# A change to a kernel

A Trainium2 kernel in raw Bass. Each change is traced through the code before it is run; then its result is given, and at the end why.

## The inputs

The reference program's inputs, by name, type and shape:

~~~text
L0_attn_a_out: float32 [2, 2048, 128]
L0_attn_a_W_write: float32 [128, 128]
L0_attn_a_W_read: float32 [128, 128]
L0_attn_a_W_beta: float32 [8, 128]
L0_attn_a_decay: float32 [8]
L0_attn_b_Wk: float32 [128, 128]
L0_attn_b_Wv: float32 [128, 128]
L0_attn_b_Wo: float32 [128, 128]
L0_attn_b_freqs: float32 [128]
L0_ffn_gate_w: float32 [128, 8]
L0_ffn_dense_1_w: float32 [8, 512, 128]
L0_ffn_dense_1_b: float32 [8, 512]
L0_ffn_dense_2_w: float32 [8, 128, 256]
L0_ffn_dense_2_b: float32 [8, 128]
~~~

## The kernel

This version passes the check below. Parts that the changes do not touch are left out, as marked.

~~~python
import math
from contextlib import ExitStack
import concourse.bass as bass
from concourse import mybir
F32 = mybir.dt.float32
F32R = mybir.dt.float32r
I32 = mybir.dt.int32
U32 = mybir.dt.uint32
ALU = mybir.AluOpType
ACT = mybir.ActivationFunctionType
AX = mybir.AxisListType.X
P = 128
B, T, D = 2, 2048, 128
H, DH = 8, 16
C = 16
NC = T // C
NT = T // P
CPT = P // C
TILES = B * NT
E, F, TOPK = 8, 256, 2
# ... lines 21 to 33 left out
def build(nc, x, w_write, w_read, w_beta, decay, w_k, w_v, w_o, freqs, gate_w, w1, b1, w2, b2, out):
    SMALL = 16640
    WT = SMALL + 8192
    XRES = WT + 26688
# ... lines 38 to 45 stand in the diff
            size *= n
        offset = cursor[area]
        cursor[area] += (size + 31) // 32 * 32
        assert cursor[area] <= limit[area], (area, name)
        return nc.alloc_sbuf_tensor_at(name, shape, dt, offset=offset)
    ctx = ExitStack()
    with ctx:
        sems = {}
        def sem(name):
            if name not in sems:
                sems[name] = ctx.enter_context(nc.semaphore(name))
            return sems[name]
        bank = [ctx.enter_context(nc.psum_tensor(f"bank{i}", [P, 512], F32)) for i in range(8)]
        ident = sb("small", "ident", [P, P])
        head_mask = sb("small", "head_mask", [P, H, DH])
        pair_mask = sb("small", "pair_mask", [P, 2, DH])
        rep = sb("small", "rep", [P, DH])
        gamma_rep = sb("small", "gamma_rep", [P, DH])
        decay_rows = sb("small", "decay_rows", [P, H])
        soft = sb("small", "soft", [P, H])
        steps = sb("small", "steps", [P, 2 * C + 1], I32)
        steps_f = sb("small", "steps_f", [P, 2 * C + 1])
        power = sb("small", "power", [P, 2 * C + 1, H])
        neg_power = sb("small", "neg_power", [P, C + 1, H])
        soft_col = sb("small", "soft_col", [P, H])
        gamma_col = sb("small", "gamma_col", [P, 1])
        wait_holder = sb("small", "wait_holder", [P, 1])
        freq_col = sb("small", "freq_col", [P, 1])
        iota8_i = sb("small", "iota8_i", [P, E], I32)
        iota8 = sb("small", "iota8", [P, E])
        half = sb("small", "half", [P, GT])
        b1_col = sb("small", "b1_col", [P, E, FC, 2])
        b1v_col = sb("small", "b1v_col", [P, E, FC])
        b2_rows = sb("small", "b2_rows", [E, D])
        gate_sb = sb("small", "gate_sb", [D, E])
        stat = sb("small", "stat", [P, TILES, 6])
        mean = sb("small", "mean", [P, TILES])
        dev = sb("small", "dev", [P, TILES])
        sumsq = sb("small", "sumsq", [P, TILES])
        var = sb("small", "var", [P, TILES])
        rstd = sb("small", "rstd", [P, TILES])
        w1t = sb("wt", "w1t", [D, E * FC * 2, P])
        w2t = sb("wt", "w2t", [P, E * FC, D])
        wsmall = sb("wt", "wsmall", [D, 4, D])
        w_write_t, w_read_t, w_v_t, w_o_t = (wsmall[:, i, :] for i in range(4))
        w_beta_t = sb("wt", "w_beta_t", [D, H])
        xres = sb("xres", "xres", [P, TILES, D])
        vk = sb("l2", "vk", [P, B, NC, 2, DH])
        pk = sb("l2", "pk", [P, B, NC, 2, DH])
        tt = sb("l2", "tt", [P, B, NC, C])
        rq = sb("l2", "rq", [P, B, NC, C])
        cursor["nat"] += 65536
        w1n = sb("nat", "w1n", [P, E * FC * 2, D])
        w2n = sb("nat", "w2n", [D, E * FC, P])
        wn = sb("nat", "wn", [D, 4, D])
        wbn = sb("nat", "wbn", [H, D])
        xc = [sb("chunk", f"xc{b}", [NC, C + 1, D]) for b in range(B)]
        sq = sb("chunk", "sq", [NC, C + 1, D])
        tri = sb("chunk", "tri", [NC, C, H, C])
        att = sb("chunk", "att", [NC, C, H, C])
        ca = sb("chunk", "ca", [NC, C, P])
        cb = sb("chunk", "cb", [NC, C, P])
        diag = sb("chunk", "diag", [NC, 2, C, H])
        diag_n = sb("chunk", "diag_n", [NC, C, H])
        beta = sb("chunk", "beta", [NC, C, H])
        bgam = sb("chunk", "bgam", [NC, C, H])
        s17 = sb("chunk", "s17", [NC, C + 1])
# ... lines 113 to 118 stand in the diff
        qt = [sb("expand", f"qt{b}", [P, CPT, C]) for b in range(B)]
        mt = [sb("expand", f"mt{b}", [P, CPT, DH]) for b in range(B)]
        state = [sb("expand", f"state{b}", [P, CPT + 1, DH]) for b in range(B)]
        ot = [sb("expand", f"ot{b}", [P, P]) for b in range(B)]
        vk_tile = [sb("expand", f"vk_tile{b}", [P, CPT, 2, DH]) for b in range(B)]
        pk_tile = [sb("expand", f"pk_tile{b}", [P, CPT, 2, DH]) for b in range(B)]
        p_tile = [sb("expand", f"p_tile{b}", [P, CPT, 2, DH]) for b in range(B)]
        w1_hi = sb("split", "w1_hi", [D, E * FC * 2, P], F32R)
        w1_lo = sb("split", "w1_lo", [D, E * FC * 2, P], F32R)
        cos_t = sb("trig", "cos_t", [D, T])
        sin_t = sb("trig", "sin_t", [D, T])
        ang = sb("trig", "ang", [D, T])
        turn = sb("trig", "turn", [D, T])
        position = sb("turn", "position", [D, T], I32)
        hrow = sb("ffn", "hrow", [P, GT, D])
        ht = [sb("ffn", f"ht{i}", [D, GW]) for i in range(2)]
        ht_hi = [sb("ffn", f"ht_hi{i}", [D, GW], F32R) for i in range(2)]
        ht_lo = [sb("ffn", f"ht_lo{i}", [D, GW], F32R) for i in range(2)]
        gates = sb("ffn", "gates", [P, GT, E])
        top = sb("ffn", "top", [P, GT, 8])
        topi = sb("ffn", "topi", [P, GT, 8], U32)
        topf = sb("ffn", "topf", [P, GT, 8])
        gap = sb("ffn", "gap", [P, 2, GT])
        wsel = sb("ffn", "wsel", [P, 2, GT])
        hot = sb("ffn", "hot", [P, 2, GT, E])
        wrow = [sb("ffn", f"wrow{i}", [P, GT, E]) for i in range(2)]
        wtr = sb("ffn", "wtr", [E, GW])
        vact = [sb("ffn", f"vact{i}", [P, GW]) for i in range(2)]
        gs = [sb("ffn", f"gs{i}", [P, GW]) for i in range(2)]
        hmid = [[sb("ffn", f"hmid{i}{c}", [P, GW]) for c in range(FC)] for i in range(2)]
        htr = sb("ffn", "htr", [D, GW])
        hrow_r = sb("ffn", "hrow_r", [P, GT, D])
        ones_row = sb("ffn", "ones_row", [D, GW])
        vc = sb("ffn", "vc", [D, 2, GW])
        trace = sb("ffn", "trace", [D, 2, GW])
        carry = sb("ffn", "carry", [D, 2])
        keep = sb("ffn", "keep", [D, GROUPS])
        back = sb("ffn", "back", [D, 2, GW])
        retr = sb("ffn", "retr", [D, GW])
# ... lines 158 to 160 left out
        def diagonal(tensor, shift, rows):
            return bass.AP(tensor, shift * H * C, [[C * H * C, NC], [H * C + 1, rows], [C, H]])
        def over_pair(operand):
            return operand.unsqueeze(2).to_broadcast([P, CPT, 2, DH])
        def over_width(scale, n):
            return scale.unsqueeze(3).to_broadcast([P, n, H, DH])
        mask = pair_mask[:, :, :].unsqueeze(1).to_broadcast([P, CPT, 2, DH])
        ORDER = ("v", "kb", "kd", "r", "p", "t")
        UNITS = 4 * len(ORDER)
        L2_BANK = (6, 7)
        def l2_source(kind, i):
            if kind in ("p", "t"):
                return {"p": att, "t": tri}[kind][:, i, :, :].rearrange("p h j -> p (h j)")
            return {"v": cb, "kb": ca, "kd": cb, "r": ca}[kind][:, i, :]
        def l2_dest(unit):
            b, kind, q = unit // UNITS, ORDER[unit % UNITS // 4], unit % 4
            dest = {"v": vk[:, b, :, 0, :], "kb": vk[:, b, :, 1, :], "p": pk[:, b, :, 0, :], "kd": pk[:, b, :, 1, :],
                    "t": tt[:, b, :, :], "r": rq[:, b, :, :]}[kind]
# ... lines 179 to 184 stand in the diff
        def unit_after(t, b, ahead):
            return t + (b + ahead) // B, (b + ahead) % B
        def exists(t):
            return not isinstance(t, int) or 0 <= t < NT
        def run_slots(engine, slot):
# ... lines 190 to 192 left out
            with engine.Fori(1, NT - 2) as t:
# ... lines 194 to 226 left out
        def _(sp):
            for b in range(B):
                sp.dma_start(xc[b][:, 1:C + 1, :], x_chunk[b]).then_inc(sem("x_loaded"), 16)
                sp.dma_start(xc[b][1:NC, 0, :], x_chunk[b, 0:NC - 1, C - 1, :]).then_inc(sem("x_loaded"), 16)
            sp.dma_start(xres[:, :, :], x_tile).then_inc(sem("xres_loaded"), 16)
            sp.dma_start(b1_col[:, :, :, :].rearrange("p e c k -> p (e c) k"),
                         b1.rearrange("e (c p k) -> p (e c) k", c=FC, k=2)).then_inc(sem("small_loaded"), 16)
            sp.dma_start(b2_rows[:, :], b2).then_inc(sem("small_loaded"), 16)
            sp.dma_start(gate_sb[:, :], gate_w).then_inc(sem("small_loaded"), 16)
# ... lines 236 to 247 stand in the diff
                    sp.wait_ge(sem(f"o_mm{b}"), t + 1)
                    sp.dma_start(p_tile[b][:, :, :, :], pk[:, b, bass.ds(t * CPT, CPT), :, :]).then_inc(sem(f"p_tile{b}"), 16)
            unrolled_slots(slot)
            with sp.Fori(0, GROUPS) as g:
                sp.wait_ge(sem("added"), g * E + (GROUPS + 1) * E + 1)
                sp.dma_start(out_tile[:, bass.ds(g * GT, GT), :],
                             xres[:, bass.ds(g * GT, GT), :]).then_inc(sem("stored"), 16)
            sp.wait_ge(sem("stored"), 16 * GROUPS)
        @block.gpsimd
        def _(pool):
# ... lines 258 to 266 left out
            pool.affine_select(out=head_mask[:, :, :], in_=head_mask[:, :, :], compare_op=ALU.is_ge, fill=0.0,
                               base=0, pattern=[[-DH, H], [0, DH]], channel_multiplier=1).then_inc(sem("mask_low"), 1)
            pool.wait_ge(sem("mask_low"), 1)
            pool.affine_select(out=head_mask[:, :, :], in_=head_mask[:, :, :], compare_op=ALU.is_ge, fill=0.0,
                               base=DH - 1, pattern=[[DH, H], [0, DH]], channel_multiplier=-1).then_inc(sem("head_mask"), 1)
            pool.iota(steps[:, 0:C + 1], pattern=[[1, C + 1]], base=0, channel_multiplier=0).then_inc(sem("iotas"), 1)
# ... lines 273 to 278 stand in the diff
                pool.memset(att[:, :, :, :], 0.0).then_inc(sem("att_zero"), 1)
                pool.memset(tri[:, :, :, :], 0.0).then_inc(sem("tri_zero"), 1)
# ... lines 281 to 288 stand in the diff
                    pool.wait_ge(sem("diag"), C * b + delta)
                    if delta < C:
                        low = rows - 1
                        if delta > 1:
                            pool.wait_ge(sem("tri_diag"), (C - 1) * b + delta - 1)
                        pool.tensor_tensor(diag_n[:, 0:low, :], g[:, 0:low, :],
                                           neg_power[:, delta:delta + 1, :].to_broadcast([NC, low, H]),
                                           ALU.mult).then_inc(sem("diag_n"), 1)
                        pool.wait_ge(sem("diag_n"), (C - 1) * b + delta)
                        pool.tensor_tensor(diagonal(tri, delta, low), diag_n[:, 0:low, :], beta[:, delta:C, :],
                                           ALU.mult).then_inc(sem("tri_diag"), 1)
# ... lines 300 to 305 stand in the diff
                               ALU.mult).then_inc(sem("res_scaled"), 1)
            pool.wait_ge(sem("res_scaled"), 1)
            pool.tensor_tensor(xres[:, :, :], xres[:, :, :], mean[:, :].unsqueeze(2).to_broadcast(wide),
                               ALU.add).then_inc(sem("res_ready"), 1)
            pool.wait_ge(sem("l2_even"), B * UNITS // 2)
            pool.wait_ge(sem("l2_odd"), B * UNITS // 2)
            def slot(t, b):
                (t1, b1), (t3, b3) = unit_after(t, b, 1), unit_after(t, b, 3)
                if exists(t1):
# ... lines 315 to 321 stand in the diff
                if exists(t1):
# ... lines 323 to 329 stand in the diff
            run_slots(pool, slot)
            def inverse_deviation(k):
                pool.wait_ge(sem("ln_var"), k + 1)
                pool.tensor_tensor(rstd[:, 0:GT], var[:, 0:GT], half[:, :], ALU.pow).then_inc(sem("ln_rstd"), 1)
            def first():
# ... lines 335 to 351 left out
        def _(act):
            for name in ("v", "s", "wtr", "uw0", "uw1", "state0", "state1"):
                act.sem_inc(sem(name), 1)
            act.dma_start(decay_rows[:, :], decay.rearrange("(a h) -> a h", a=1).to_broadcast([P, H])).then_inc(sem("decay_loaded"), 16)
# ... lines 356 to 368 left out
            act.wait_ge(sem("soft_col"), 1)
            act.activation(gamma_col[:, :], soft_col[:, 0:1], ACT.Exp, scale=-float(C)).then_inc(sem("gamma_col"), 1)
            act.wait_ge(sem("wsmall_mm"), 1)
# ... lines 372 to 386 stand in the diff
                                   ACT.Copy).then_inc(sem("hx"), 1)
                act.wait_ge(sem("beta_mm"), b + 1)
                act.activation(beta[:, :, :].rearrange("p i h -> p (i h)"), bank[4][:, 0:C * H],
                               ACT.Sigmoid).then_inc(sem("beta"), 1)
                if b == 0:
                    for g, (_, dest, at) in enumerate(W_GROUPS):
                        act.wait_ge(sem("w_mm"), g + 1)
# ... lines 394 to 402 stand in the diff
                t2 = unit_after(t, b, 2)[0]
                before = unit_after(t, b, -2)[0]
                for n in range(CPT):
                    if exists(t):
                        act.wait_ge(sem(f"state_mm{b}"), t * CPT + n + 2)
                        act.activation(state[b][:, n + 1, :], bank[4 + n % 2][:, n * DH:(n + 1) * DH],
                                       ACT.Copy).then_inc(sem(f"state{b}"), 1)
# ... lines 410 to 416 stand in the diff
                                   ACT.Copy).then_inc(sem(f"uw{b}"), 1)
            run_slots(act, slot)
            act.wait_ge(sem("angles"), 1)
            act.activation(sin_t[:, :], sin_t[:, :], ACT.Sin).then_inc(sem("trig"), 1)
            act.activation(cos_t[:, :], cos_t[:, :], ACT.Sin).then_inc(sem("trig"), 1)
            def columns(k, i):
                act.wait_ge(sem("ht_mm"), k)
                act.activation(ht_hi[i][:, :], bank[0][:, :], ACT.Copy).then_inc(sem("ht_hi"), 1)
                act.activation(ht[i][:, :], bank[0][:, :], ACT.Copy).then_inc(sem("ht"), 1)
# ... lines 426 to 428 left out
            def first():
                columns(1, 0)
                softmax(0)
            def group(g, i, rotor, last):
                for n in range(UP):
                    e, c, k = n // FC, n % FC, n % 2
                    if n == 1:
                        act.wait_ge(sem("wt_mm"), g + 1)
                        act.activation(wtr[:, :], bank[1][0:E, :], ACT.Copy).then_inc(sem("wtr"), 1)
                    if n == 4 and rotor:
                        act.wait_ge(sem("ht_mm"), rotor_k(g))
                        act.activation(htr[:, :], bank[0][:, :], ACT.Copy).then_inc(sem("ht"), 1)
# ... lines 441 to 452 left out
        def _(pe):
            for name in ("down", "bt_y_mm", "uw_mm0", "uw_mm1", "qm_mm0", "qm_mm1", "state_mm0", "state_mm1", "o_mm0", "o_mm1"):
# ... lines 455 to 457 left out
            for i in range(4):
                mm = pe.transpose(bank[5][:, i * P:(i + 1) * P], wn[:, i, :], ident[:, :])
            mm.then_inc(sem("wsmall_mm"), 1)
# ... lines 461 to 467 stand in the diff
                        pe.wait_ge(sem("v_src"), 4 * b)
                    for i in range(4 * q, 4 * q + 4):
                        mm = pe.transpose(bank[q][:, i % 4 * P:(i % 4 + 1) * P], xc[b][:, i + 1, :], ident[:, :])
                    mm.then_inc(sem("hx_mm"), 1)
                for q in range(4):
                    pe.wait_ge(sem("hx"), 4 * b + q + 1)
                    for i in range(4 * q, 4 * q + 4):
                        mm = pe.matmul(bank[q][:, i % 4 * P:(i % 4 + 1) * P], ca[:, i, :], w_write_t, start=True, stop=True)
                    mm.then_inc(sem("v_mm"), 1)
                for i in range(C):
                    mm = pe.matmul(bank[4][:, i * H:(i + 1) * H], ca[:, i, :], w_beta_t[:, :], start=True, stop=True)
                mm.then_inc(sem("beta_mm"), 1)
                if b == 0:
                    pe.wait_ge(sem("w1_loaded"), 16)
                    pe.wait_ge(sem("w2_loaded"), 16)
                    for g, (src, _, at) in enumerate(W_GROUPS):
# ... lines 484 to 486 left out
                            pe.wait_ge(sem("w_evac"), g)
                        for m in range(4):
                            mm = pe.transpose(bank[W_BANK[g % 2]][:, m * P:(m + 1) * P], src[:, at + m, :], ident[:, :])
# ... lines 490 to 495 stand in the diff
                        pe.wait_ge(sem("diag_used"), C * (b + 1))
                    elif kind == "t":
                        pe.wait_ge(sem("row_added"), (C - 2) * (b + 1))
                    else:
                        pe.wait_ge(sem(f"{kind}_src"), b + 1)
                    if unit >= 2:
                        pe.wait_ge(sem("l2_odd" if unit % 2 else "l2_even"), unit // 2)
                    for i in range(4 * q, 4 * q + 4):
                        mm = pe.transpose(bank[L2_BANK[unit % 2]][:, i % 4 * P:(i % 4 + 1) * P], l2_source(kind, i), ident[:, :])
# ... lines 505 to 515 stand in the diff
                    pe.wait_ge(sem(f"vk_tile{b}"), 16 * (t + 1))
                    pe.wait_ge(sem(f"uw{b}"), t + 1)
                for n in range(lo, hi):
                    mm = product(bank[b][:, n * 32:n * 32 + 32], ex[b]["t"][:, n, :, :],
                                 vk_tile[b][:, n, :, :].rearrange("p k d -> p (k d)"))
                if hi == CPT:
                    mm.then_inc(sem(f"uw_mm{b}"), 1)
            def qm_products(t, b, lo, hi):
                if lo == 0:
                    pe.wait_ge(sem(f"ex_w{b}"), t + 1)
                    pe.wait_ge(sem(f"pk_tile{b}"), 16 * (t + 1))
                    pe.wait_ge(sem(f"qt{b}"), t + 1)
                for n in range(lo, hi):
                    mm = product(bank[2 + b][:, n * 32:n * 32 + 32], ex[b]["w"][:, n, :, :],
                                 pk_tile[b][:, n, :, :].rearrange("p k d -> p (k d)"))
                if hi == CPT:
                    mm.then_inc(sem(f"qm_mm{b}"), 1)
            def state_step(t, b, n):
# ... lines 534 to 543 stand in the diff
                else:
                    pe.wait_ge(sem(f"state{b}"), t * CPT + n + 1)
                product(dest, ex[b]["m"][:, n, :, :], state[b][:, n, :], start=False).then_inc(sem(f"state_mm{b}"), 1)
            def o_products(t, b, lo, hi):
                if lo == 0:
                    pe.wait_ge(sem(f"ex_s{b}"), t + 1)
                    pe.wait_ge(sem(f"ex_u{b}"), t + 2)
                    pe.wait_ge(sem(f"p_tile{b}"), 16 * (t + 1))
                    pe.wait_ge(sem(f"x1_{b}"), t + 1)
                for n in range(lo, hi):
                    dest = bank[6 + b][:, n * C:(n + 1) * C]
                    product(dest, ex[b]["u"][:, n, :, :], p_tile[b][:, n, 0, :], stop=False)
                    mm = product(dest, ex[b]["s"][:, n, :, :], qt[b][:, n, :], start=False)
                if hi == CPT:
                    mm.then_inc(sem(f"o_mm{b}"), 1)
            def slot(t, b):
                (t1, b1), (tb, bb) = unit_after(t, b, 1), unit_after(t, b, -1)
                t2, before = unit_after(t, b, 2)[0], unit_after(t, b, -2)[0]
                half_tile, pair = CPT // 2, CPT // 4
# ... lines 563 to 571 stand in the diff
                        pe.matmul(bank[6 + b][:, P:2 * P], ot[b][:, :], w_read_t, start=True, stop=True).then_inc(sem(f"y_mm{b}"), 1)
                    if n >= 4 and exists(tb):
                        o_products(tb, bb, (n - 4) * pair, (n - 3) * pair)
            unrolled_slots(slot)
            def rows_to_columns(k, rows):
                pe.wait_ge(sem("ln_rows"), k)
                for q in range(GT):
                    mm = pe.transpose(bank[0][:, q * P:(q + 1) * P], rows[:, q, :], ident[:, :])
                mm.then_inc(sem("ht_mm"), 1)
            def gates_of(g, i, k, rotor):
# ... lines 582 to 585 left out
                for q in range(GT):
                    mm = pe.matmul(bank[1][:, q * E:(q + 1) * E], ht[i][:, q * P:(q + 1) * P], gate_sb[:, :], start=True, stop=True)
                mm.then_inc(sem("gate_mm"), 1)
            def up(g, i, n):
                pe.wait_ge(sem("v"), g * UP + max(n, 1))
                pe.wait_ge(sem("s"), g * UP + max(n, 1))
                for at, dest in ((2 * n, bank[2 + n % 2]), (2 * n + 1, bank[4 + n % 2])):
                    pe.matmul(dest[:, :], w1_hi[:, at, :], ht_hi[i][:, :], start=True, stop=False)
                    pe.matmul(dest[:, :], w1_hi[:, at, :], ht_lo[i][:, :], start=False, stop=False)
                    mm = pe.matmul(dest[:, :], w1_lo[:, at, :], ht_hi[i][:, :], start=False, stop=True)
                mm.then_inc(sem("up"), 1)
            def down(g, e):
                pe.wait_ge(sem("h"), g * UP + FC * (e + 1) + 1)
                pe.wait_ge(sem("added"), g * E + max(e, 1))
                for q in range(GT):
                    for c in range(FC):
                        mm = pe.matmul(bank[6 + e % 2][:, q * D:(q + 1) * D], hmid[e % 2][c][:, q * P:(q + 1) * P],
                                       w2t[:, FC * e + c, :], start=(c == 0), stop=(c == FC - 1))
                mm.then_inc(sem("down"), 1)
# ... lines 605 to 608 left out
            def first():
# ... lines 610 to 612 left out
            def group(g, i, rotor, last):
                pe.wait_ge(sem("wrow"), g + 1)
                for q in range(GT):
                    mm = pe.transpose(bank[1][0:E, q * P:(q + 1) * P], wrow[i][:, q, :], ident[:, :])
                mm.then_inc(sem("wt_mm"), 1)
                for e in range(E):
                    if e + 1 < E:
                        for c in range(FC):
                            up(g, i, FC * (e + 1) + c)
                            if e == 0 and c == 0:
# ... lines 623 to 625 left out
                                for q in range(GT):
                                    mm = pe.matmul(bank[0][:, q * D:(q + 1) * D], wtr[:, q * P:(q + 1) * P], b2_rows[:, :], start=True, stop=True)
                                mm.then_inc(sem("bias_mm"), 1)
# ... lines 629 to 641 left out
                    if e == E - 1 and rotor:
                        pe.wait_ge(sem("retr"), g + 1)
                        for q in range(GT):
                            mm = pe.matmul(bank[0][:, q * D:(q + 1) * D], retr[:, q * P:(q + 1) * P], w_o_t, start=True, stop=True)
                        mm.then_inc(sem("bt_y_mm"), 1)
# ... lines 647 to 649 left out
        def _(dve):
# ... lines 651 to 669 left out
            dve.tensor_tensor(power[:, :, :], steps_f[:, :].unsqueeze(2).to_broadcast(shape),
                              soft[:, :].unsqueeze(1).to_broadcast(shape), ALU.mult).then_inc(sem("power_arg"), 1)
# ... lines 672 to 698 left out
            def l2_evac(*units):
                for unit in units:
                    dve.wait_ge(sem("l2_mm"), unit + 1)
                    dve.tensor_copy(l2_dest(unit), l2_bank(unit)).then_inc(sem("l2_odd"), 1)
            dve.wait_ge(sem("pad_zero"), B)
            for b in range(B):
# ... lines 705 to 722 left out
                keys = xc[b][:, :, :].rearrange("p i (h d) -> p i h d", h=H)
# ... lines 724 to 726 left out
                turned = [s[:, :, :].rearrange("p d (h i) -> p i h d", h=H) for s in (ca, cb)]
                for q in range(4):
                    dve.wait_ge(sem("v_mm"), 4 * b + q + 1)
                    dve.tensor_tensor(turned[1][:, 4 * q:4 * q + 4, :, :], bank[q][:, :].rearrange("p (i h d) -> p i h d", i=4, h=H),
                                      over_width(beta[:, 4 * q:4 * q + 4, :], 4), ALU.mult).then_inc(sem("v_src"), 1)
                dve.wait_ge(sem("beta_mm"), b + 1)
                dve.tensor_tensor(turned[0], keys[:, 0:C, :, :], over_width(bgam[:, :, :], C), ALU.mult).then_inc(sem("kb_src"), 1)
                first = UNITS * b
                l2_evac(first + 1, first + 3)
                dve.wait_ge(sem("l2_mm"), first + 4)
                dve.tensor_tensor(turned[1], keys[:, 0:C, :, :], over_width(power[:, C + 1:2 * C + 1, :], C), ALU.mult).then_inc(sem("kd_src"), 1)
                l2_evac(first + 5, first + 7)
                dve.wait_ge(sem("l2_mm"), first + 8)
                dve.tensor_tensor(ca[:, :, :].rearrange("p i (h d) -> p i h d", h=H), keys[:, 1:C + 1, :, :],
                                  over_width(power[:, 1:C + 1, :], C), ALU.mult).then_inc(sem("r_src"), 1)
                l2_evac(first + 9, first + 11)
                for delta in range(1, C + 1):
                    rows = C + 1 - delta
                    if delta > 1:
                        dve.wait_ge(sem("diag"), C * b + delta - 1)
                    link(dve.tensor_tensor(sq[:, 0:rows, :], xc[b][:, delta:C + 1, :], xc[b][:, 0:rows, :], ALU.mult))
                    if C * b + delta > 2:
                        dve.wait_ge(sem("diag_used"), C * b + delta - 2)
                    dve.tensor_reduce(diag[:, delta % 2, 0:rows, :], sq[:, 0:rows, :].rearrange("p i (h d) -> p i h d", h=H),
                                      AX, ALU.add).then_inc(sem("diag"), 1)
                l2_evac(first + 13, first + 15)
                dve.wait_ge(sem("tri_diag"), (C - 1) * (b + 1))
                dve.wait_ge(sem("tri_one"), b + 1)
                steps_done = (C - 2) * b
                for k in range(1, C - 1):
                    shape = [NC, C - 1 - k, H, k]
                    a_col = tri[:, k + 1:C, :, k:k + 1].to_broadcast(shape)
                    t_row = tri[:, k:k + 1, :, 0:k].to_broadcast(shape)
                    size = (C - 1 - k) * H * k
                    step = sq[:, :, :].rearrange("p i d -> p (i d)")[:, 0:size].rearrange("p (i h j) -> p i h j", h=H, j=k)
                    if k > 1:
                        dve.wait_ge(sem("row_added"), steps_done + k - 1)
                    link(dve.tensor_tensor(step, a_col, t_row, ALU.mult))
                    last = dve.tensor_tensor(tri[:, k + 1:C, :, 0:k], tri[:, k + 1:C, :, 0:k], step, ALU.add)
                    last.then_inc(sem("row_added"), 1)
                l2_evac(first + 17, first + 19, first + 21, first + 23)
                if b == 0:
                    dve.wait_ge(sem("xres_loaded"), 16)
                    for t in range(TILES):
                        ins = dve.bn_stats(stat[:, t, :], xres[:, t, :])
                    ins.then_inc(sem("ln_stat"), 1)
                    variance(TILES, 0)
                    dve.wait_ge(sem("ln_rstd"), 1)
# ... lines 775 to 777 left out
                    dve.tensor_scalar(rstd[:, :], var[:, :], 1.0, None, ALU.add).then_inc(sem("res_scale"), 1)
            dve.wait_ge(sem("l2_even"), B * UNITS // 2)
            dve.wait_ge(sem("l2_odd"), B * UNITS // 2)
# ... lines 781 to 786 stand in the diff
                    link(dve.tensor_copy(ang[:, :], position[:, :]))
                    link(dve.tensor_scalar(ang[:, :], ang[:, :], freq_col[:, :], None, ALU.mult))
                    link(dve.tensor_scalar(turn[:, :], ang[:, :], 1 / TWO_PI, MAGIC, ALU.mult, ALU.add))
                if part == 1:
                    link(dve.tensor_scalar(turn[:, :], turn[:, :], MAGIC, None, ALU.subtract))
                    for share in (PI_A, PI_B, PI_C):
                        link(dve.scalar_tensor_tensor(out=ang[:, :], in0=turn[:, :], scalar=-share, in1=ang[:, :],
                                                      op0=ALU.mult, op1=ALU.add))
                if part == 2:
                    link(dve.tensor_scalar(sin_t[:, :], ang[:, :], PI_LOW, -PI_LOW, ALU.min, ALU.max))
                    link(dve.scalar_tensor_tensor(out=cos_t[:, :], in0=sin_t[:, :], scalar=-1.0, in1=sin_t[:, :],
                                                  op0=ALU.mult, op1=ALU.max))
                    dve.tensor_scalar(cos_t[:, :], cos_t[:, :], -1.0, math.pi / 2, ALU.mult, ALU.add).then_inc(sem("angles"), 1)
            def slot(t, b):
                (t1, b1), (tb, bb) = unit_after(t, b, 1), unit_after(t, b, -1)
                before = unit_after(t, b, -2)[0]
                if isinstance(t, int) and NT - 2 <= t < NT:
                    size = E * FC // 2
                    part = slice((B * (t + 2 - NT) + b) * size, (B * (t + 2 - NT) + b + 1) * size)
                    dve.tensor_copy(w1_hi[:, part, :], w1t[:, part, :]).then_inc(sem("w1_hi"), 1)
# ... lines 807 to 813 stand in the diff
                if exists(tb):
                    dve.wait_ge(sem(f"state{bb}"), (tb + 1) * CPT + 1)
                    dve.tensor_tensor(ex[bb]["s"][:, :, :, :], over_pair(state[bb][:, 0:CPT, :]), mask, ALU.mult).then_inc(sem(f"ex_s{bb}"), 1)
# ... lines 817 to 838 stand in the diff
            def layernorm_statistics(k, first_tile):
                if not isinstance(k, int) or k > 1:
                    dve.wait_ge(sem("ln_rows"), k - 1)
                dve.memset(wait_holder[:, :], 0.0)
                for q in range(GT):
                    ins = dve.bn_stats(stat[:, q, :], xres[:, bass.ds(first_tile + q, 1), :].rearrange("p a d -> p (a d)"))
# ... lines 845 to 886 left out
            def first():
# ... lines 888 to 892 left out
            def group(g, i, rotor, last):
# ... lines 894 to 917 left out
                def rotate():
                    dve.wait_ge(sem("bt_v_mm"), g)
                    dve.wait_ge(sem("carried"), g)
                    for k, table in enumerate((cos_t, sin_t)):
                        dve.tensor_tensor(vc[:, k, :], bank[1][:, :], table[:, bass.ds((g - 1) % (GROUPS // B) * GW, GW)], ALU.mult).then_inc(sem("rotated"), 1)
# ... lines 923 to 979 left out
            dve.wait_ge(sem("trig"), 2)
# ... lines 981 to 1000 left out
~~~

## The check

Each version is built for the chip and then run in the instruction-level simulator with its race detector on. The run must end, and the outputs must be finite and agree with the reference within bounds. A version can fail by a data race, a semaphore race, a deadlock, NaN or inf, wrong values, a read of memory that it has not written, or a refusal by the build. The simulator fills memory that was never written with NaN and refuses most reads of bytes that still belong to an earlier tile.

## Change 1, to the kernel above

~~~diff
--- before.py
+++ after.py
@@ -38,8 +38,8 @@
     L2 = XRES + 16384
     WORK = L2 + 98304
     END = nc.sbuf_usable_end
-    cursor = {"small": SMALL, "wt": WT, "xres": XRES, "l2": L2, "trig": L2, "turn": L2 + 24576, "ffn": L2 + 32768, "nat": L2, "chunk": WORK, "expand": WORK, "split": WORK + 25600}
-    limit = {"small": WT, "wt": XRES, "xres": L2, "l2": WORK, "trig": L2 + 32768, "turn": L2 + 32768, "ffn": WORK, "nat": WORK, "chunk": END, "expand": WORK + 25600, "split": END}
+    cursor = {"small": SMALL, "wt": WT, "xres": XRES, "l2": L2, "trig": L2, "turn": L2 + 24576, "ffn": L2 + 32768, "nat": L2, "chunk": WORK, "early": WORK, "expand": WORK, "split": WORK + 25600}
+    limit = {"small": WT, "wt": XRES, "xres": L2, "l2": WORK, "trig": L2 + 32768, "turn": L2 + 32768, "ffn": WORK, "nat": WORK, "chunk": END, "early": WORK + 8704, "expand": WORK + 25600, "split": END}
     def sb(area, name, shape, dt=F32):
         size = 4
         for n in shape[1:]:
@@ -113,6 +113,8 @@
         r17 = sb("chunk", "r17", [NC, C + 1])
         s136 = sb("chunk", "s136", [NC, C + 1, H])
         r136 = sb("chunk", "r136", [NC, C + 1, H])
+        early_t = [sb("early", f"early_t{i}", [P, CPT, 2, DH]) for i in range(2)]
+        early_w = [sb("early", f"early_w{i}", [P, CPT, 2, DH]) for i in range(2)]
         kinds = ("t", "w", "u", "k", "m", "s")
         ex = [{k: sb("expand", f"ex_{k}{b}", [P, CPT, 2, DH]) for k in kinds} for b in range(B)]
         uw = [sb("expand", f"uw{b}", [P, CPT, 2, DH]) for b in range(B)]
@@ -179,6 +181,10 @@
             return dest.rearrange("p n x -> p x n")[:, 4 * q:4 * q + 4, :]
         def l2_bank(unit):
             return bank[L2_BANK[unit % 2]][:, :].rearrange("p (x n) -> p x n", x=4)
+        EARLY_ROUNDS = range(NT + 1)
+        EARLY_SPLIT = 6
+        def early_tile(r):
+            return slice(r * CPT, (r + 1) * CPT)
         n_w1, n_w2 = E * FC * 2 // 4, E * FC // 4
         W_GROUPS = [(w1n, w1t, 4 * g) for g in range(n_w1)] + [(w2n, w2t, 4 * g) for g in range(n_w2)]
         W_BANK = (5, 4)
@@ -236,12 +242,18 @@
             sp.dma_start(freq_col[:, :], freqs.rearrange("(d a) -> d a", a=1)).then_inc(sem("small_loaded"), 16)
             sp.wait_ge(sem("l2_even"), B * UNITS // 2)
             sp.wait_ge(sem("l2_odd"), B * UNITS // 2)
+            sp.wait_ge(sem("early_uw"), NT)
+            sp.wait_ge(sem("early_qm"), 2 * NT)
             def slot(t, b):
-                (t3, b3), t2 = unit_after(t, b, 3), unit_after(t, b, 2)[0]
-                if exists(t3):
+                (t1, b1), (t3, b3), t2 = unit_after(t, b, 1), unit_after(t, b, 3), unit_after(t, b, 2)[0]
+                if exists(t1) and not b1:
+                    sp.wait_ge(sem("state_mm0"), t1 * CPT + 1)
+                    sp.wait_ge(sem("ex_u0"), t1 + 1)
+                    sp.dma_start(vk_tile[0][:, :, :, :], vk[:, 0, bass.ds(t1 * CPT, CPT), :, :]).then_inc(sem("vk_tile0"), 16)
+                if exists(t3) and b3:
                     sp.wait_ge(sem(f"uw_mm{b3}"), t3 + 1)
                     sp.dma_start(vk_tile[b3][:, :, :, :], vk[:, b3, bass.ds(t3 * CPT, CPT), :, :]).then_inc(sem(f"vk_tile{b3}"), 16)
-                if exists(t2):
+                if exists(t2) and b:
                     sp.wait_ge(sem(f"qm_mm{b}"), t2 + 1)
                     sp.dma_start(pk_tile[b][:, :, :, :], pk[:, b, bass.ds(t2 * CPT, CPT), :, :]).then_inc(sem(f"pk_tile{b}"), 16)
                 if exists(t):
@@ -273,6 +285,18 @@
             pool.iota(steps[:, C + 1:2 * C + 1], pattern=[[-1, C]], base=C - 1, channel_multiplier=0).then_inc(sem("iotas"), 1)
             pool.iota(iota8_i[:, :], pattern=[[1, E]], base=0, channel_multiplier=0).then_inc(sem("iotas"), 1)
             pool.memset(half[:, :], -0.5).then_inc(sem("half"), 1)
+            def early_round(r):
+                if r < NT:
+                    if r >= 2:
+                        pool.wait_ge(sem("early_uw_mm"), r - 1)
+                    pool.tensor_tensor(early_t[r % 2][:, :, :, :], over_pair(tt[:, 0, early_tile(r), :]), mask,
+                                       ALU.mult).then_inc(sem("early_t"), 1)
+                if r >= 1:
+                    pool.wait_ge(sem("early_uw"), r)
+                    if r >= 3:
+                        pool.wait_ge(sem("early_qm_mm"), r - 2)
+                    pool.tensor_tensor(early_w[(r - 1) % 2][:, :, :, :], over_pair(vk[:, 0, early_tile(r - 1), 1, :]), mask,
+                                       ALU.mult).then_inc(sem("early_w"), 1)
             for b in range(B):
                 if b:
                     pool.wait_ge(sem("l2_mm"), UNITS)
@@ -281,8 +305,16 @@
                 pool.wait_ge(sem("att_zero"), b + 1)
                 pool.wait_ge(sem("tri_zero"), b + 1)
                 pool.memset(diagonal(tri, 0, C), 1.0).then_inc(sem("tri_one"), 1)
+                if b:
+                    pool.wait_ge(sem("l2_even"), UNITS // 2)
+                    pool.wait_ge(sem("l2_odd"), UNITS // 2)
+                    pool.wait_ge(sem("row_added"), C - 2)
+                    for r in EARLY_ROUNDS[:EARLY_SPLIT]:
+                        early_round(r)
                 pool.wait_ge(sem("neg_power"), 1)
                 pool.wait_ge(sem("beta"), b + 1)
+                if b:
+                    early_round(EARLY_SPLIT)
                 for delta in range(1, C + 1):
                     rows = C + 1 - delta
                     g = diag[:, delta % 2, :, :]
@@ -300,6 +332,8 @@
                     pool.tensor_tensor(diagonal(att, delta - 1, rows), g[:, 0:rows, :],
                                        power[:, delta - 1:delta, :].to_broadcast([NC, rows, H]),
                                        ALU.mult).then_inc(sem("diag_used"), 1)
+                    if b and EARLY_SPLIT + delta in EARLY_ROUNDS:
+                        early_round(EARLY_SPLIT + delta)
             wide = [P, TILES, D]
             pool.wait_ge(sem("res_scale"), 1)
             pool.tensor_tensor(xres[:, :, :], xres[:, :, :], rstd[:, :].unsqueeze(2).to_broadcast(wide),
@@ -315,7 +349,7 @@
                     pool.wait_ge(sem(f"state_mm{b1}"), t1 * CPT + 1)
                     pool.tensor_tensor(ex[b1]["k"][:, :, :, :], over_pair(pk[:, b1, bass.ds(t1 * CPT, CPT), 1, :]), mask,
                                        ALU.mult).then_inc(sem(f"ex_k{b1}"), 1)
-                if exists(t3):
+                if exists(t3) and b3:
                     pool.wait_ge(sem(f"uw_mm{b3}"), t3 + 1)
                     pool.tensor_tensor(ex[b3]["t"][:, :, :, :], over_pair(tt[:, b3, bass.ds(t3 * CPT, CPT), :]), mask,
                                        ALU.mult).then_inc(sem(f"ex_t{b3}"), 1)
@@ -323,7 +357,7 @@
                     pool.wait_ge(sem(f"mt{b1}"), t1 + 2)
                     pool.tensor_tensor(ex[b1]["m"][:, :, :, :], over_pair(mt[b1][:, :, :]), mask,
                                        ALU.mult).then_inc(sem(f"ex_m{b1}"), 1)
-                if isinstance(t, int) and (t, b) == (NT - 2, 0):
+                if isinstance(t, int) and (t, b) == (NT - 2, 1):
                     for side in range(B):
                         pool.wait_ge(sem(f"vk_tile{side}"), 16 * NT)
                     pool.iota(position[:, :], pattern=[[1, T]], base=0, channel_multiplier=0).then_inc(sem("positions"), 1)
@@ -372,15 +406,33 @@
             act.activation(wsmall[:, :, :].rearrange("p i d -> p (i d)"), bank[5][:, :], ACT.Copy).then_inc(sem("w_evac"), 1)
             act.wait_ge(sem("wbeta_mm"), 1)
             act.activation(w_beta_t[:, :], bank[4][:, 0:H], ACT.Copy).then_inc(sem("wbeta"), 1)
+            def early_round(r):
+                if r < NT:
+                    act.wait_ge(sem("early_uw_mm"), r + 1)
+                    act.activation(vk[:, 0, early_tile(r), :, :].rearrange("p n k d -> p (n k d)"), bank[r % 2][:, 0:CPT * 2 * DH],
+                                   ACT.Copy).then_inc(sem("early_uw"), 1)
+                if r >= 1:
+                    qm = bank[2 + (r - 1) % 2][:, 0:CPT * 2 * DH].rearrange("p (n k d) -> p n k d", n=CPT, k=2)
+                    act.wait_ge(sem("early_qm_mm"), r)
+                    act.activation(tt[:, 0, early_tile(r - 1), :], qm[:, :, 0, :], ACT.Copy).then_inc(sem("early_qm"), 1)
+                    act.activation(vk[:, 0, early_tile(r - 1), 1, :], qm[:, :, 1, :], ACT.Copy).then_inc(sem("early_qm"), 1)
             for b in range(B):
                 act.wait_ge(sem("centred"), b + 1)
                 act.activation(sq[:, :, :], xc[b][:, :, :], ACT.Square).then_inc(sem("sq"), 1)
+                if b:
+                    early_round(2)
                 act.wait_ge(sem("chunk_var"), b + 1)
                 act.activation(s17[:, :], s17[:, :], ACT.Sqrt).then_inc(sem("chunk_std"), 1)
+                if b:
+                    early_round(3)
                 act.wait_ge(sem("normed"), b + 1)
                 act.activation(sq[:, :, :], xc[b][:, :, :], ACT.Square).then_inc(sem("sq"), 1)
+                if b:
+                    early_round(4)
                 act.wait_ge(sem("head_sq"), b + 1)
                 act.activation(s136[:, :, :], s136[:, :, :], ACT.Sqrt).then_inc(sem("head_norm"), 1)
+                if b:
+                    early_round(5)
                 for q in range(4):
                     act.wait_ge(sem("hx_mm"), 4 * b + q + 1)
                     act.activation(ca[:, 4 * q:4 * q + 4, :].rearrange("p i n -> p (i n)"), bank[q][:, :],
@@ -394,9 +446,14 @@
                         act.activation(dest[:, at:at + 4, :].rearrange("p m d -> p (m d)"), bank[W_BANK[g % 2]][:, :],
                                        ACT.Copy).then_inc(sem("w_evac"), 1)
                 for unit in range(UNITS * b, UNITS * (b + 1), 2):
+                    if b and unit == UNITS + 4 * ORDER.index("p"):
+                        for r in EARLY_ROUNDS[EARLY_SPLIT:]:
+                            early_round(r)
                     act.wait_ge(sem("l2_mm"), unit + 1)
                     act.activation(l2_dest(unit), l2_bank(unit), ACT.Copy).then_inc(sem("l2_even"), 1)
                 if b == 0:
+                    for r in range(2):
+                        early_round(r)
                     act.wait_ge(sem("ln_var"), 1)
                     act.activation(rstd[:, :], var[:, :], ACT.Sqrt).then_inc(sem("ln_rstd"), 1)
             def slot(t, b):
@@ -410,7 +467,7 @@
                     if n == 1 and exists(before):
                         act.wait_ge(sem(f"o_mm{b}"), before + 2)
                         act.activation(ot[b][:, :], bank[6 + b][:, 0:P], ACT.Copy).then_inc(sem(f"ot{b}"), 1)
-                if exists(t2):
+                if exists(t2) and b:
                     act.wait_ge(sem(f"uw_mm{b}"), t2 + 2)
                     act.wait_ge(sem(f"ex_u{b}"), t2 + 1)
                     act.activation(uw[b][:, :, :, :].rearrange("p n k d -> p (n k d)"), bank[b][:, 0:CPT * 2 * DH],
@@ -461,7 +518,35 @@
             pe.transpose(bank[4][:, 0:H], wbn[:, :], ident[0:H, 0:H]).then_inc(sem("wbeta_mm"), 1)
             pe.wait_ge(sem("w_evac"), 1)
             pe.wait_ge(sem("wbeta"), 1)
+            PAIRS = [slice(q * 2 * DH, (q + 1) * 2 * DH) for q in range(H // 2)]
+            def product(dest, stationary, moving, start=True, stop=True):
+                for q in PAIRS:
+                    mm = pe.matmul(dest[q, :], stationary[q, :, :].rearrange("p k d -> p (k d)"), moving[q, :], start=start, stop=stop)
+                return mm
+            def early_round(r):
+                if r < NT:
+                    pe.wait_ge(sem("early_t"), r + 1)
+                    if r >= 2:
+                        pe.wait_ge(sem("early_uw"), r - 1)
+                    for n in range(CPT):
+                        mm = product(bank[r % 2][:, n * 32:n * 32 + 32], early_t[r % 2][:, n, :, :],
+                                     vk[:, 0, r * CPT + n, :, :].rearrange("p k d -> p (k d)"))
+                    mm.then_inc(sem("early_uw_mm"), 1)
+                if r >= 1:
+                    pe.wait_ge(sem("early_w"), r)
+                    if r >= 3:
+                        pe.wait_ge(sem("early_qm"), 2 * (r - 2))
+                    for n in range(CPT):
+                        mm = product(bank[2 + (r - 1) % 2][:, n * 32:n * 32 + 32], early_w[(r - 1) % 2][:, n, :, :],
+                                     pk[:, 0, (r - 1) * CPT + n, :, :].rearrange("p k d -> p (k d)"))
+                    mm.then_inc(sem("early_qm_mm"), 1)
             for b in range(B):
+                if b:
+                    pe.wait_ge(sem("v_src"), 4)
+                    for r in EARLY_ROUNDS[:EARLY_SPLIT]:
+                        early_round(r)
+                    pe.wait_ge(sem("early_uw"), EARLY_SPLIT)
+                    pe.wait_ge(sem("early_qm"), 2 * (EARLY_SPLIT - 1))
                 pe.wait_ge(sem("normed"), b + 1)
                 for q in range(4):
                     if b:
@@ -490,6 +575,9 @@
                         mm.then_inc(sem("w_mm"), 1)
                 for unit in range(UNITS * b, UNITS * (b + 1)):
                     kind, q = ORDER[unit % UNITS // 4], unit % 4
+                    if b and kind == "p" and q == 0:
+                        for r in EARLY_ROUNDS[EARLY_SPLIT:]:
+                            early_round(r)
                     if kind == "v":
                         pe.wait_ge(sem("v_src"), 4 * (b + 1))
                     elif kind == "p":
@@ -505,11 +593,7 @@
                     mm.then_inc(sem("l2_mm"), 1)
             pe.wait_ge(sem("l2_even"), B * UNITS // 2)
             pe.wait_ge(sem("l2_odd"), B * UNITS // 2)
-            PAIRS = [slice(q * 2 * DH, (q + 1) * 2 * DH) for q in range(H // 2)]
-            def product(dest, stationary, moving, start=True, stop=True):
-                for q in PAIRS:
-                    mm = pe.matmul(dest[q, :], stationary[q, :, :].rearrange("p k d -> p (k d)"), moving[q, :], start=start, stop=stop)
-                return mm
+            pe.wait_ge(sem("early_qm"), 2 * NT)
             def uw_products(t, b, lo, hi):
                 if lo == 0:
                     pe.wait_ge(sem(f"ex_t{b}"), t + 1)
@@ -534,10 +618,13 @@
                 dest = bank[4 + n % 2][:, n * DH:(n + 1) * DH]
                 if n == 0:
                     pe.wait_ge(sem(f"ex_k{b}"), t + 1)
-                    pe.wait_ge(sem(f"uw{b}"), t + 2)
+                    if b:
+                        pe.wait_ge(sem("uw1"), t + 2)
+                    else:
+                        pe.wait_ge(sem("vk_tile0"), 16 * (t + 1))
                 if n == 1:
                     pe.wait_ge(sem(f"state{1 - b}"), (t + b) * CPT + 1)
-                product(dest, ex[b]["k"][:, n, :, :], uw[b][:, n, 0, :], stop=False)
+                product(dest, ex[b]["k"][:, n, :, :], (uw[1] if b else vk_tile[0])[:, n, 0, :], stop=False)
                 if n == 0:
                     pe.wait_ge(sem(f"ex_m{b}"), t + 1)
                     pe.wait_ge(sem(f"first{b}"), t + 1)
@@ -563,9 +650,9 @@
                 for n in range(CPT):
                     if exists(t):
                         state_step(t, b, n)
-                    if n < 2 and exists(t2):
+                    if n < 2 and exists(t2) and b:
                         uw_products(t2, b, n * half_tile, (n + 1) * half_tile)
-                    if n in (2, 3) and exists(t1):
+                    if n in (2, 3) and exists(t1) and b1:
                         qm_products(t1, b1, (n - 2) * half_tile, (n - 1) * half_tile)
                     if n == 3 and exists(before):
                         pe.wait_ge(sem(f"ot{b}"), before + 1)
@@ -781,6 +868,7 @@
             for b in range(B):
                 dve.memset(state[b][:, 0, :], 0.0).then_inc(sem(f"first{b}"), 1)
             dve.wait_ge(sem("res_ready"), 1)
+            dve.wait_ge(sem("early_qm"), 2 * NT)
             def angles(part):
                 if part == 0:
                     dve.wait_ge(sem("positions"), 1)
@@ -807,7 +895,7 @@
                     dve.wait_ge(sem("w1_hi"), B * (t + 2 - NT) + b + 1)
                     dve.tensor_tensor(w1_lo[:, part, :], w1t[:, part, :], w1_hi[:, part, :].bitcast(F32),
                                       ALU.subtract).then_inc(sem("w1_lo"), 1)
-                if exists(t1):
+                if exists(t1) and b1:
                     dve.wait_ge(sem(f"uw{b1}"), t1 + 2)
                     dve.wait_ge(sem(f"qm_mm{b1}"), t1 + 1)
                     dve.tensor_tensor(ex[b1]["w"][:, :, :, :], over_pair(uw[b1][:, :, 1, :]), mask, ALU.mult).then_inc(sem(f"ex_w{b1}"), 1)
@@ -817,22 +905,31 @@
                     dve.wait_ge(sem(f"ex_s{bb}"), tb + 1)
                     dve.tensor_copy(state[bb][:, 0, :], state[bb][:, CPT, :]).then_inc(sem(f"first{bb}"), 1)
                 if exists(t1):
-                    qm = bank[2 + b1][:, 0:CPT * 2 * DH].rearrange("p (n k d) -> p n k d", n=CPT, k=2)
-                    dve.wait_ge(sem(f"qm_mm{b1}"), t1 + 2)
-                    dve.tensor_tensor(mt[b1][:, :, :], gamma_rep[:, :].unsqueeze(1).to_broadcast([P, CPT, DH]), qm[:, :, 1, :],
+                    if b1:
+                        dve.wait_ge(sem("qm_mm1"), t1 + 2)
+                        m_part = bank[3][:, 0:CPT * 2 * DH].rearrange("p (n k d) -> p n k d", n=CPT, k=2)[:, :, 1, :]
+                    else:
+                        dve.wait_ge(sem("vk_tile0"), 16 * (t1 + 1))
+                        m_part = vk_tile[0][:, :, 1, :]
+                    dve.tensor_tensor(mt[b1][:, :, :], gamma_rep[:, :].unsqueeze(1).to_broadcast([P, CPT, DH]), m_part,
                                       ALU.subtract).then_inc(sem(f"mt{b1}"), 1)
                 if exists(t):
-                    qm = bank[2 + b][:, 0:CPT * 2 * DH].rearrange("p (n k d) -> p n k d", n=CPT, k=2)
+                    if b:
+                        q_part = bank[3][:, 0:CPT * 2 * DH].rearrange("p (n k d) -> p n k d", n=CPT, k=2)[:, :, 0, :]
+                        u_part = uw[1][:, :, 0, :]
+                    else:
+                        q_part = tt[:, 0, bass.ds(t * CPT, CPT), :]
+                        u_part = vk_tile[0][:, :, 0, :]
                     dve.wait_ge(sem(f"o_mm{b}"), t + 1)
-                    dve.tensor_tensor(qt[b][:, :, :], rq[:, b, bass.ds(t * CPT, CPT), :], qm[:, :, 0, :],
+                    dve.tensor_tensor(qt[b][:, :, :], rq[:, b, bass.ds(t * CPT, CPT), :], q_part,
                                       ALU.subtract).then_inc(sem(f"qt{b}"), 1)
-                    dve.tensor_tensor(ex[b]["u"][:, :, :, :], over_pair(uw[b][:, :, 0, :]), mask, ALU.mult).then_inc(sem(f"ex_u{b}"), 1)
+                    dve.tensor_tensor(ex[b]["u"][:, :, :, :], over_pair(u_part), mask, ALU.mult).then_inc(sem(f"ex_u{b}"), 1)
                 if exists(before):
                     dve.wait_ge(sem(f"y_mm{b}"), before + 1)
                     here = xres[:, bass.ds(before + b * NT, 1), :].rearrange("p a d -> p (a d)")
                     dve.tensor_tensor(here, here, bank[6 + b][:, P:2 * P], ALU.add).then_inc(sem(f"x1_{b}"), 1)
                 if isinstance(t, int):
-                    angles(t * B + b - (NT - 2) * B - 1)
+                    angles(t * B + b - (NT - 1) * B)
             run_slots(dve, slot)
             for b in range(B):
                 dve.wait_ge(sem(f"x1_{b}"), NT + 1)
~~~

### Trace

1. Hunks in order.
- Areas: a new `early` area at WORK, limit WORK + 8704, on top of `chunk`. It holds `early_t0/1` and `early_w0/1`, `[P, 8, 2, 16]` fp32, 1024 bytes each.
- Constants: `EARLY_ROUNDS = range(17)` (NT = 16) and `EARLY_SPLIT = 6`.
- SP: waits on `early_uw` 16 and `early_qm` 32. `vk_tile0` is loaded one unit ahead, and `pk_tile` only for b = 1.
- Pool: rounds 0..5 before the `beta` wait of b = 1, round 6 after it, rounds 7..16 after deltas 1..10. `ex_t0` goes, and `position` moves to slot (14, 1).
- Act: rounds 0, 1 at the end of b = 0; 2..5 between the layer norm steps of b = 1; 6..16 before unit `UNITS + 16` = 40. `uw0` goes.
- PE: `product` moves up. Rounds 0..5 open b = 1 and rounds 6..16 precede unit 40. Banks 0/1 hold uw, banks 2/3 hold qm. Batch 0 leaves `uw_products` and `qm_products`, and `state_step` takes `vk_tile0`.
- DVE: waits `early_qm` 32. Batch 0 reads `tt` and `vk_tile0`, `ex_w0` goes, and `angles` moves one unit later.

2. Space. `xc0` is 17*128*4 = 8704 bytes, and the four early tiles take 4096 of them. Is `xc0` dead by then? Its last DVE readers are the `sq` products of b = 0, ahead of `row_added` 14. The PE and Act readers precede the 24 units of b = 0. Pool waits `l2_even` 12, `l2_odd` 12 and `row_added` 14 before round 0, so the overlap is closed by `pool.wait_ge(sem("row_added"), C - 2)` and its two neighbours.

3. Double buffering.
- Round 2 writes `early_t0` after `early_uw_mm` 1, so tile 0 has been consumed.
- Round 3 writes `early_w0` (tile 2) after `early_qm_mm` 1, the reader of tile 0.
- On PE, round 2 overwrites bank 0 after `early_uw` 1. Round 3 overwrites bank 2 after `early_qm` 2, both copies of tile 0.
- Middle round 8: `early_t0` needs `early_uw_mm` 7 (tile 6), bank 0 needs `early_uw` 7, bank 3 needs `early_qm` 12 (tile 5). Each matches.
- The last round, 16, handles only tile 15 of qm.

4. In-place writes. Act writes `vk[:, 0, tile]` after `early_uw_mm`, hence after PE read it. Pool reads the W half after `early_uw`, and Act overwrites that half after `early_qm_mm`, which follows `early_w`. Pool's read of `tt` precedes `early_t`, so Act's `tt` write is ordered as well. No race appears here.

5. Banks 0..3 against the chunk stage. Before round 0, PE waits `v_src` 4, so DVE has read batch 0's products. After round 5 it waits `early_uw` 6 and `early_qm` 10, the exact counts Act gives for rounds 0..5. Before unit 24 PE waits `v_src` 8, so the later rounds find these banks free.

6. Does the first group of rounds progress? Act rounds 0 and 1 come before its `ln_var` wait. DVE then waits `ln_rstd`, but Pool's gate `row_added` 14 is already given by DVE. Pool round 1 needs `early_uw` 1 from Act round 0. PE round 1 needs `early_t` 2 and `early_w` 1. Act round 1 completes and releases DVE. Rounds 2..5 need only Pool, PE and Act. Act then copies hx, `beta` reaches 2, and Pool runs round 6: `early_uw_mm` 5, `early_uw` 6 and `early_qm_mm` 4 are all present. `early_uw` stands at 6.

7. Does the second group progress? Pool delta 1 of b = 1 needs `diag` 17 and gives `diag_used` 17. Pool then calls `early_round(7)`. `early_uw_mm` 6 is present, `early_t` becomes 8, then `pool.wait_ge(sem("early_uw"), r)` asks for 7. Only Act round 6 gives it, after `early_uw_mm` 7, which only PE round 6 gives. PE reaches round 6 at unit 40 (`kind == "p" and q == 0`), after unit 39, the last "r" unit.

8. Can unit 39 be issued while Pool stands in round 7? PE waits `l2_odd` ≥ 39 // 2 = 19. The odd units below 39 are 1, 3, ..., 37, nineteen of them, so unit 37 must be evacuated. The final waits ask for `B * UNITS // 2` = 24 with 24 odd units, so the count has no spare increment. Unit 37 is `first + 13` with `first` = 24. DVE evacuates it in `l2_evac(first + 13, first + 15)`, after the whole delta loop. Before that loop the last evacuations are `first + 9` and `first + 11`, which leave `l2_odd` at 12 + 6 = 18.

9. Can DVE finish the delta loop without Pool? DVE waits `diag_used` ≥ `C * b + delta - 2`. Delta 2 asks for 16, present. Delta 3 asks for 17, given before round 7. Delta 4 asks for 18, Pool's delta 2, which stands behind round 7 on Pool's queue. DVE stops at delta 4.

10. The cycle: Pool waits `early_uw` 7 (Act); Act waits `early_uw_mm` 7 (PE round 6); PE waits `l2_odd` 19 at unit 39 (DVE); DVE waits `diag_used` 18 (Pool delta 2). Could Act help? It evacuates even units only; 36 and 38 go through and it stops in round 6. In b = 0 Pool runs no rounds in its delta loop, so the late evacuation was harmless there. The left-out lines sit around other stages, and the increments of `l2_odd` and `diag_used` are in print.

11. Remaining places. `vk_tile0` is reloaded after `state_mm0` and `ex_u0`, covering its PE and DVE readers. Overwriting `mt0` is ordered through `state_mm0`, since PE waited `ex_m0`. `position` waits both `vk_tile` at 256, and slot (14, 1) of SP issues the last `vk_tile0` load, so that wait can be met. The new Pool operands are all in SBUF, and Act writes fp32 from PSUM to SBUF; both are legal.

12. Weighing: buffers, banks and slot phase hold up, but the cycle of step 10 depends on no timing, since every edge is a queue order or an exact count. The forecast is a deadlock in the chunk stage of batch 1, with `early_uw` at 6, `l2_odd` at 18 and `diag_used` at 17, before any output is written.

Verdict before the run: it deadlocks (chance of passing: 3 in 100).

### Result

The version deadlocked.

~~~text
DeadlockException: Deadlock detected!
simulate(): machine quiescent with 27 timeline(s) still parked — deadlock:
  core 0 I-1066: parked on SemWait { wait: SyncWait { sync_type: semaphore, id: 142, ant_name: Some("early_uw_mm"), wait_mode: sem_ge_imm, wait_value: Some(7), wait_reg: None }, receive_overhead_ns: 8 }
  core 0 I-12568: parked on SemWait { wait: SyncWait { sync_type: semaphore, id: 137, ant_name: Some("diag_used"), wait_mode: sem_ge_imm, wait_value: Some(18), wait_reg: None }, receive_overhead_ns: 7 }
[cut]
~~~

## Trying a fix

Step 10 found this cycle: I-1066 is Act round 6 waiting `early_uw_mm` 7, and I-12568 is DVE's delta 4 waiting `diag_used` 18. The message is cut before the PE and Pool waits. PE's rounds must precede unit 39, not follow it.

~~~diff
--- before.py
+++ after.py
@@ -576,5 +576,5 @@
                 for unit in range(UNITS * b, UNITS * (b + 1)):
                     kind, q = ORDER[unit % UNITS // 4], unit % 4
-                    if b and kind == "p" and q == 0:
+                    if b and kind == "r" and q == 3:
                         for r in EARLY_ROUNDS[EARLY_SPLIT:]:
                             early_round(r)
~~~

Unit 38 needs only even evacuations, so PE reaches rounds 6..16 without DVE's late `l2_evac`. Act evacuates 38, then runs the same rounds; Pool passes rounds 7..16 between deltas, and unit 39 issues once DVE leaves its loop. Rounds use banks 0..3, free since `v_src` 8, and no count changes. The early tiles are still read before the final L2 counts. The risk is a slot-phase fault hidden so far. Chance of passing: 88 in 100.

The patched version passed the check.

The run confirms, in the simulator only and not on a chip, that rounds 6..16 complete ahead of unit 39. The cycle is cured with every count kept. "must precede unit 39" is too strong: DVE could also evacuate unit 37 before its delta loop. "needs only even evacuations" omits `r_src` 2. Unit 39 now queues behind round 16, and its `l2_odd` 19 still comes only after DVE's delta loop.

## Why change 1 failed

The rule, from code and message: each engine's stream blocks at an unmet wait, so work placed behind that wait cannot supply the count that releases it. Before the change Pool ran no early rounds in its delta loop, so nothing in that loop depended on PE passing unit 39, and the late evacuation of unit 37 was harmless. The Trainium skill's page "Debugging Trainium Hangs" names unsatisfiable waits as a cause, so a chip would likely hang too (not run).

The trace in hindsight. Steps 7 to 10 decided it, and their counts hold when recounted. Step 6's "Rounds 2..5 need only Pool, PE and Act" is too narrow: on Act's queue these rounds stand behind waits for `centred`, `chunk_var`, `normed` and `head_sq`, which no early round gives. The deadlock lies past them. The slot-stage checks in step 11 rest partly on left-out lines of `run_slots`, and the failing run ends before that stage. The patched version still has those accesses, so its pass supports them in the simulator only. Step 10's trust in left-out lines is borne out by the message and by the pass.

To carry over. When new rounds are interleaved into existing loops on several engines, follow each engine's next wait at the joint state, counting semaphores that a later evacuation on another queue must still supply.
